# A change to a kernel

A Trainium2 kernel in Tile for eight cores. Each change is traced through the code before it is run; then its result is given, and at the end why.

## The inputs

From the reference program:

~~~python
kernel_name = 'mk_decoder_preln_d1_seqx_r8_b1c0e4'
~~~

The reference program's inputs, by name, type and shape, before any split over the cores:

~~~text
x: bfloat16 [16, 128, 256]
ctx_2048: bfloat16 [16, 128, 256]
L0_attn_W_qkv: bfloat16 [256, 768]
L0_attn_b_qkv: bfloat16 [768]
L0_attn_W_out: bfloat16 [256, 256]
L0_attn_b_out: bfloat16 [256]
L0_xattn_Wh: bfloat16 [2, 128, 128]
L0_xattn_wg_w: bfloat16 [256, 256]
L0_xattn_wo_w: bfloat16 [256, 256]
L0_xattn_gn_gamma: bfloat16 [256]
L0_xattn_gn_beta: bfloat16 [256]
L0_ffn_W_up: bfloat16 [256, 256]
L0_ffn_W_down: bfloat16 [256, 256]
L0_ffn_W_gate: bfloat16 [8, 256]
L0_ffn_W_expert: bfloat16 [256, 256]
~~~

## The kernel

This version passes the check below.

~~~python
import numpy as np
import ml_dtypes
from concourse import bass, mybir
from concourse.libnrt import PhysicalAddress, logical_to_physical_core_id
from concourse.kernels.custom_comms.operand import get_peer_info
BF = mybir.dt.bfloat16
F32 = mybir.dt.float32
ALU = mybir.AluOpType
ACTF = mybir.ActivationFunctionType
AX = mybir.AxisListType
N_CORES = 8
NEG = -1e30
def input_shard_spec():
    quad = ("core_b", "hbm")
    return {"x": (quad, "core_a", None), "ctx_2048": (quad, None, None)}
def _constants():
    p = np.arange(128)
    k = np.arange(64)
    ident = np.eye(128)
    mask = np.where(k[None, :] <= (p % 64)[:, None], 0.0, NEG)
    par = np.stack([(p // 16) % 2 == 0, (p // 16) % 2 == 1], axis=1).astype(np.float64)
    blob = np.concatenate([ident, -ident, mask, par], axis=1).astype(ml_dtypes.bfloat16)
    gam = 1.0 - 2.0 ** (-5.0 - np.arange(2, dtype=np.float64))
    idx = np.arange(128, dtype=np.float64)
    expo = idx[None, :] - idx[:, None]
    D = np.where(expo[None] <= 0, gam[:, None, None] ** expo[None], 0.0)
    Dn = D / np.sqrt(D.sum(axis=-1))[:, None, :] / np.sqrt(128.0)
    per = [Dn[:, 64 * w : 64 * w + 64, :].reshape(128, 128) for w in range(2)]
    dn = np.concatenate([per[r // 4] for r in range(N_CORES)], axis=0).astype(np.float32)
    return blob, np.ascontiguousarray(dn)
def _pa(arm, logical):
    at = PhysicalAddress.from_phys(logical_to_physical_core_id(logical))
    return PhysicalAddress(arm.pa.node_id, at.rid, at.pnc)
def _bc(ap, n):
    return ap.unsqueeze(2).to_broadcast([ap.shape[0], ap.shape[1], n])
def _bm(ap, n):
    return ap.unsqueeze(1).to_broadcast([ap.shape[0], n, ap.shape[1]])
def kernel(tc, ins, outs):
    nc = tc.nc
    out = outs[0]
    blob, dn = _constants()
    c_blob = nc.inline_tensor(blob, name="c_blob")
    c_dn = nc.inline_tensor(dn, name="c_dn")
    V, A, P, T, S = nc.vector, nc.scalar, nc.gpsimd, nc.tensor, nc.sync
    ET = mybir.EngineType
    with tc.sbuf_pool(name="sb", bufs=1) as sb, tc.psum_pool(name="psr", bufs=8) as psr:
        def bank(name, cols=512, dt=F32):
            return psr.tile([128, cols], dt, name=name, tag="r")
        def tbank(name):
            return bank(name, 1024, BF)
        def sbt(name, shape, dt=BF):
            return sb.tile(shape, dt, name=name)
        def mm(o, l, r, start=False):
            T.matmul(o, lhsT=l, rhs=r, start=start, stop=True, skip_group_check=True)
        def w_tile(key):
            return sbt(key, [128, 2, 256])
        def w_load(eng, w, key):
            eng.dma_start(out=w[:, :, 0:256], in_=ins[key].rearrange("(k p) n -> p k n", p=128))
        x = sbt("x", [128, 2, 256])
        cst = sbt("cst", [128, 322])
        ident, negid, mask = cst[:, 0:128], cst[:, 128:256], cst[:, 256:320]
        wqkv = sbt("wqkv", [128, 2, 768])
        brow = sbt("brow", [128, 256])
        ctx = sbt("ctx", [128, 4, 256])
        wh = sbt("wh", [128, 2, 128])
        wout, wo, wg = w_tile("L0_attn_W_out"), w_tile("L0_xattn_wo_w"), w_tile("L0_xattn_wg_w")
        wup, wdn = w_tile("L0_ffn_W_up"), w_tile("L0_ffn_W_down")
        wex = sbt("wex", [128, 2, 256])
        wgt = sbt("wgt", [128, 2, 8])
        wgate = sbt("wgate", [128, 256])
        rows = sbt("rows", [128, 768])
        rows2 = sbt("rows2", [128, 128])
        bvb = sbt("bvb", [128, 2])
        vcf = sbt("vcf", [128, 4], F32)
        dnt = sbt("dnt", [128, 128], F32)
        ones = sbt("ones", [128, 512])
        eps = sbt("eps", [128, 2], F32)
        vbd = sbt("vbd", [128, 4, 8, 34])
        parf = sbt("parf", [128, 2], F32)
        ev = sbt("ev", [128, 3, 128])
        fin = sbt("fin", [128, 16, 256])
        bsrc = ins["L0_attn_b_qkv"]
        V.memset(ones[:], 1.0)
        V.memset(rows2[:], 0.0)
        V.memset(wgate[:], 0.0)
        P.memset(rows[:], 0.0)
        P.memset(brow[:], 0.0)
        P.dma_start(out=rows[0:1, :], in_=bsrc[:].unsqueeze(0))
        P.dma_start(out=brow[0:1, :], in_=ins["L0_attn_b_out"][:].unsqueeze(0))
        qkv_src = ins["L0_attn_W_qkv"].rearrange("(k p) n -> p k n", p=128)
        xv = ins["x"].rearrange("(t b) s f -> t (b s) f", b=2)
        S.dma_start(out=x[:, 0, :], in_=xv[0])
        A.dma_start(out=x[:, 1, :], in_=xv[1])
        S.dma_start(out=cst[:], in_=c_blob[:, :])
        S.dma_start(out=wqkv[:, :, 0:512], in_=qkv_src[:, :, 0:512])
        S.dma_start(out=wqkv[:, :, 512:768], in_=qkv_src[:, :, 512:768])
        w_load(S, wout, "L0_attn_W_out")
        S.dma_start(out=ctx[:], in_=ins["ctx_2048"].rearrange("b p f -> p b f"))
        S.dma_start(out=wh[:], in_=ins["L0_xattn_Wh"].rearrange("h d e -> d h e"))
        w_load(S, wo, "L0_xattn_wo_w")
        S.dma_start(out=rows2[0:2, :], in_=ins["L0_xattn_gn_gamma"].rearrange("(c p) -> c p", p=128))
        S.dma_start(out=rows2[2:4, :], in_=ins["L0_xattn_gn_beta"].rearrange("(c p) -> c p", p=128))
        w_load(S, wup, "L0_ffn_W_up")
        w_load(S, wdn, "L0_ffn_W_down")
        w_load(S, wg, "L0_xattn_wg_w")
        S.dma_start(out=wgate[0:8, :], in_=ins["L0_ffn_W_gate"][:, :])
        w_load(S, wex, "L0_ffn_W_expert")
        pid = nc.sync.partition_id()
        S.dma_start(out=dnt[:], in_=c_dn[bass.ds(pid * 128, 128), :])
        P.memset(fin[:], 0.0)
        with (
            tc.collective(replica_groups=[list(range(N_CORES))], shared_outs=[ev[:], fin[:]], sems=5) as cc,
            tc.manual_schedule(engines={ET.PE, ET.Activation, ET.DVE, ET.Pool}),
        ):
            A.preload_act_table_set("natural_log_exp_and_others")
            V.memset(eps[:, 0:1], 1e-5)
            V.memset(eps[:, 1:2], 1e-3)
            V.memset(vbd[:], 0.0)
            V.memset(vbd[0:64, :, :, 16:17], 1.0)
            V.memset(vbd[64:128, :, :, 33:34], 1.0)
            def warm(n, dep=None):
                wb = bank("warm")
                for _ in range(n):
                    l = ones[:, 0:128] if dep is None else dep
                    mm(wb[:], l, ones[:], True)
            warm(5)
            def rsqrt(o, var, e, scale=1.0):
                A.activation(out=o, in_=var, func=ACTF.Ln, bias=eps[:, e : e + 1], scale=scale)
                A.activation(out=o, in_=o, func=ACTF.Exp, scale=-0.5)
            def stats(src):
                st = sb.tile([128, 6], F32, name="st", tag="st", bufs=4)
                V.bn_stats(out=st[:], in_=src)
                mv = sb.tile([128, 2], F32, name="mv", tag="mv", bufs=4)
                V.bn_aggr(out=mv[:], in_=st[:])
                return mv
            def std(mv):
                rs = sb.tile([128, 1], F32, name="rs", tag="rs", bufs=4)
                rsqrt(rs[:], mv[:, 1:2], 0)
                return rs
            def norm(dst, src, mv, rs):
                V.tensor_scalar(out=dst, in0=src, scalar1=mv[:, 0:1], scalar2=rs[:], op0=ALU.subtract, op1=ALU.mult)
            def tr2(src, name):
                ps = tbank(name)
                for k in range(2):
                    T.transpose(ps[:, 128 * k : 128 * k + 128], src[:, 128 * k : 128 * k + 128], ident)
                return ps[:, 0:256].rearrange("p (k n) -> p k n", k=2)
            xn = [sbt(f"xn{t}", [128, 256]) for t in range(2)]
            xnt = sbt("xnt", [128, 2, 256])
            mv0 = stats(x[:, 0, :])
            rs0 = std(mv0)
            mv1 = stats(x[:, 1, :])
            rs1 = std(mv1)
            norm(xn[0][:], x[:, 0, :], mv0, rs0)
            norm(xn[1][:], x[:, 1, :], mv1, rs1)
            ss = [bank(f"S{j}") for j in range(4)]
            def mask_add(j, start=False):
                mm(ss[j][:].rearrange("p (g n) -> p g n", g=8), ident, _bm(mask, 8), start)
            mask_add(0, True)
            mask_add(1, True)
            wjk = sbt("wjk", [128, 256])
            wsum = sbt("wsum", [128, 4], F32)
            nwm = sbt("nwm", [128, 4], F32)
            woutc = sbt("woutc", [128, 2, 256])
            sel = sbt("sel", [128, 64])
            def row_sums(w_, c):
                for k in range(2):
                    A.activation(out=wjk[:], in_=w_[:, k, :], func=ACTF.Copy, accum_out=wsum[:, c + k : c + k + 1])
                P.tensor_scalar(out=nwm[:, c : c + 2], in0=wsum[:, c : c + 2], scalar1=-1.0 / 256, scalar2=1.0, op0=ALU.mult, op1=ALU.mult)
            row_sums(wout, 0)
            for k in range(2):
                P.tensor_scalar(out=woutc[:, k, :], in0=wout[:, k, :], scalar1=nwm[:, k : k + 1], scalar2=1.0, op0=ALU.add, op1=ALU.mult)
            P.tensor_tensor(out=sel[:], in0=ident[:, 0:64], in1=ident[:, 64:128], op=ALU.add)
            xbc = sbt("xbc", [128, 2, 256])
            brepc = sbt("brepc", [128, 256])
            nb = sbt("nb", [128, 1], F32)
            for t, mv_ in ((0, mv0), (1, mv1)):
                P.tensor_scalar(out=xbc[:, t, :], in0=x[:, t, :], scalar1=mv_[:, 0:1], scalar2=1.0, op0=ALU.subtract, op1=ALU.mult)
            t0 = tr2(xn[0], "xnt0")
            V.tensor_copy(out=xnt[:, :, 0:128], in_=t0)
            t1 = tr2(xn[1], "xnt1")
            V.tensor_copy(out=xnt[:, :, 128:256], in_=t1)
            bps = bank("bps")
            for k in range(2):
                mm(bps[:, k : k + 1], rows[:, 512 + 128 * k : 640 + 128 * k], ones[:, 0:1], k == 0)
            V.tensor_copy(out=bvb[:], in_=bps[:, 0:2])
            V.tensor_copy(out=parf[:], in_=cst[:, 320:322])
            qb = bank("Q")
            for f in range(2):
                mm(qb[:, 256 * f : 256 * f + 256], rows[:, 128 * f : 128 * f + 128], ones[:, 0:256], f == 0)
            qt = [sbt(f"qt{f}", [128, 256]) for f in range(2)]
            kk = sbt("kk", [128, 2, 2, 256])
            kb = [bank(f"K{f}") for f in range(2)]
            for f in range(2):
                for k in range(2):
                    mm(kb[f][:, 0:256], wqkv[:, k, 256 + 128 * f : 384 + 128 * f], xnt[:, k, :], k == 0)
            for f in range(2):
                for k in range(2):
                    mm(qb[:, 256 * f : 256 * f + 256], wqkv[:, k, 128 * f : 128 * f + 128], xnt[:, k, :])
            def k_dve(f, e):
                V.tensor_scalar(out=kk[:, e, f, :], in0=kb[f][:, 0:256], scalar1=parf[:, e : e + 1], scalar2=None, op0=ALU.mult)
            A.activation(out=kk[:, 1, 1, :], in_=kb[1][:, 0:256], func=ACTF.Copy, scale=parf[:, 1:2])
            k_dve(0, 0)
            k_dve(0, 1)
            k_dve(1, 0)
            for f in range(2):
                A.copy(out=qt[f][:], in_=qb[:, 256 * f : 256 * f + 256])
            vps = bank("V")
            wv = wqkv[:, :, 512:768].rearrange("p k (c e d) -> p k c e d", e=2, d=16)
            for g in range(4):
                for k in range(2):
                    for e in range(2):
                        mm(
                            vps[64 * e : 64 * e + 64, 128 * g : 128 * g + 128].rearrange("p (c d) -> p c d", c=8),
                            xnt[:, k, 64 * g : 64 * g + 64],
                            wv[:, k, :, e, :],
                            k == 0,
                        )
            for f in range(2):
                for t in range(2):
                    for j in range(4):
                        for bb in range(2):
                            r = slice(32 * j, 32 * j + 32)
                            c = slice(128 * t + 64 * bb, 128 * t + 64 * bb + 64)
                            g = 128 * (2 * t + f)
                            mm(
                                ss[j][64 * bb : 64 * bb + 64, g : g + 128].rearrange("p (e n) -> p e n", e=2),
                                qt[f][r, c],
                                kk[r, :, f, c],
                                f == 0 and t == 0 and j >= 2,
                            )
            for e in range(2):
                r = slice(64 * e, 64 * e + 64)
                A.copy(out=vbd[r, :, :, 17 * e : 17 * e + 16], in_=vps[r].rearrange("p (g c d) -> p g c d", g=4, c=8))
            es, ets, etp, os_ = [], [], [], []
            def etr(j):
                ps = tbank(f"ET{j}")
                for g in range(4):
                    T.transpose(ps[:, 128 * g : 128 * g + 128], es[j][:, 128 * g : 128 * g + 128], ident)
                etp.append(ps)
            def eev(j):
                et = [sb.tile([128, 256], BF, name=f"et{t}", tag="et", bufs=8) for t in range(2)]
                for t in range(2):
                    V.tensor_copy(out=et[t][:], in_=etp[j][:, 256 * t : 256 * t + 256])
                ets.append(et)
            def pv(j, t):
                for f in range(2):
                    for bb in range(2):
                        pr = 4 * f + j
                        mm(
                            os_[t][64 * bb : 64 * bb + 64, 34 * pr : 34 * pr + 34],
                            ets[j][t][:, 128 * f + 64 * bb : 128 * f + 64 * bb + 64],
                            vbd[:, 2 * t + bb, pr, :],
                            True,
                        )
            for j in (2, 3):
                mask_add(j)
            cps = tbank("cps")
            for i in range(8):
                T.transpose(cps[:, 128 * i : 128 * i + 128], ctx[:, i // 2, 128 * (i % 2) : 128 * (i % 2) + 128], ident)
            xb = [bank(f"xb{t}") for t in range(2)]
            xbv = [xb[t][:, 0:256] for t in range(2)]
            brep = sbt("brep", [128, 256])
            def seed(t):
                mm(xbv[t], ident, x[:, t, :], True)
                mm(xbv[t], ident, brep[:])
            def soft_max(j):
                m = sb.tile([128, 8], BF, name="m", tag="m", bufs=4)
                sv = ss[j][:].rearrange("p (g n) -> p g n", g=8)
                V.tensor_reduce(out=m[:], in_=sv, op=ALU.max, axis=AX.X)
                mm(sv, negid, _bc(m[:], 64))
            def soft_exp(j):
                e = sb.tile([128, 512], BF, name="e", tag="e", bufs=4)
                A.activation(out=e[:], in_=ss[j][:], func=ACTF.Exp, scale=0.25)
                es.append(e)
            row_sums(wo, 2)
            soft_max(0)
            soft_exp(0)
            sps = xb[1][:, 256:512]
            mm(sps, ones[:, 0:128], brow[:], True)
            for k in range(2):
                mm(sps, bvb[:, k : k + 1].to_broadcast([128, 128]), wout[:, k, :])
            soft_max(1)
            soft_exp(1)
            wps = tbank("whT")
            T.transpose(wps[:, 0:128], rows2[:, :], ident)
            for h in range(2):
                T.transpose(wps[:, 128 + 128 * h : 256 + 128 * h], wh[:, h, :], ident)
            soft_max(2)
            soft_exp(2)
            etr(0)
            soft_max(3)
            soft_exp(3)
            wht = sbt("wht", [128, 2, 128])
            V.tensor_copy(out=wht[:], in_=wps[:, 128:384].rearrange("p (h n) -> p h n", h=2))
            V.tensor_copy(out=vcf[:], in_=wps[:, 0:4])
            etr(1)
            gps = xb[0][:, 256:512]
            wrp = xb[1][:, 0:2]
            for h in range(2):
                mm(gps[:, 128 * h : 128 * h + 128], wht[:, h, :], wht[:, h, :], h == 0)
                mm(wrp[:, h : h + 1], wht[:, h, :], ones[:, 0:1], h == 0)
            eev(0)
            etr(2)
            eev(1)
            etr(3)
            eev(2)
            eev(3)
            ctxt = sbt("ctxt", [128, 4, 2, 128])
            cpv = cps[:].rearrange("p (b h n) -> p b h n", b=4, h=2)
            gm = sbt("gm", [128, 2, 128])
            bsum = sbt("bsum", [128, 1], F32)
            A.activation(out=brep[:], in_=sps, func=ACTF.Copy, accum_out=bsum[:])
            A.copy(out=gm[:], in_=gps[:, 0:256].rearrange("p (h n) -> p h n", h=2))
            wr = sbt("wr", [128, 2])
            A.activation(out=wr[:], in_=wrp[:, 0:2], func=ACTF.Copy, scale=-1.0 / 256)
            for i in range(2):
                A.copy(out=ctxt[:, 2 * i : 2 * i + 2], in_=cpv[:, 2 * i : 2 * i + 2])
            os_ += [bank(f"O{t}") for t in range(2)]
            for j in range(4):
                for t in range(2):
                    pv(j, t)
            for t in range(2):
                seed(t)
            P.tensor_scalar(out=nb[:], in0=bsum[:], scalar1=-1.0 / 256, scalar2=1.0, op0=ALU.mult, op1=ALU.mult)
            P.tensor_scalar(out=brepc[:], in0=brep[:], scalar1=nb[:], scalar2=1.0, op0=ALU.add, op1=ALU.mult)
            for t in range(2):
                P.tensor_tensor(out=xbc[:, t, :], in0=xbc[:, t, :], in1=brepc[:], op=ALU.add)
            wgc, wbc, wgo, wbo = [sbt(n, [128, 2, 256]) for n in ("wgc", "wbc", "wgo", "wbo")]
            for w_, c0, cen in ((wbc, 2, True), (wgc, 0, True), (wbo, 2, False), (wgo, 0, False)):
                for k in range(2):
                    sc = vcf[:, c0 + k : c0 + k + 1]
                    if cen:
                        P.tensor_scalar(out=w_[:, k, :], in0=wo[:, k, :], scalar1=nwm[:, 2 + k : 3 + k], scalar2=sc, op0=ALU.add, op1=ALU.mult)
                    else:
                        P.tensor_scalar(out=w_[:, k, :], in0=wo[:, k, :], scalar1=sc, scalar2=1.0, op0=ALU.mult, op1=ALU.mult)
            at = [sbt(f"at{t}", [128, 256]) for t in range(2)]
            att = [sbt(f"att{t}", [128, 2, 128]) for t in range(2)]
            ovs = [os_[t][:, 0:272].rearrange("p (h d) -> p h d", h=16) for t in range(2)]
            rsum = [sbt(f"rsum{t}", [128, 16], F32) for t in range(2)]
            hps = [bank(f"H{h}") for h in range(2)]
            hh = [sbt(f"hh{h}", [128, 4, 128]) for h in range(2)]
            for t in range(2):
                V.reciprocal(out=rsum[t][:], in_=ovs[t][:, :, 16])
            for t in range(2):
                V.tensor_tensor(
                    out=at[t][:].rearrange("p (h d) -> p h d", h=16), in0=ovs[t][:, :, 0:16], in1=_bc(rsum[t][:], 16), op=ALU.mult
                )
            def hmm(h):
                mm(hps[h][:].rearrange("p (b n) -> p b n", b=4), gm[:, h, :], ctxt[:, :, h, :], True)
                A.copy(out=hh[h][:], in_=hps[h][:].rearrange("p (b n) -> p b n", b=4))
            hmm(0)
            x1v = []
            def x1_seed(t):
                x1v.append(bank(f"x1{t}")[:, 0:256].rearrange("p (k n) -> p k n", k=2))
                for k in range(2):
                    mm(x1v[t][:, k, :], xbc[:, t, 128 * k : 128 * k + 128], ident, k == 0)
            V.tensor_copy(out=att[0][:], in_=tr2(at[0], "att0"))
            x1_seed(0)
            V.tensor_copy(out=att[1][:], in_=tr2(at[1], "att1"))
            hmm(1)
            x1t = [sbt(f"x1t{t}", [128, 2, 128]) for t in range(2)]
            for t in range(2):
                for k in range(2):
                    mm(xbv[t], att[t][:, k, :], wout[:, k, :])
                if t == 1:
                    x1_seed(1)
                for k in range(2):
                    for k2 in range(2):
                        mm(x1v[t][:, k, :], woutc[:, k2, 128 * k : 128 * k + 128], att[t][:, k2, :])
            pt = [sbt(f"pt{t}", [128, 2, 128]) for t in range(2)]
            ptp = [bank(f"pt{t}") for t in range(2)]
            def scores(t):
                for h in range(2):
                    for bb in range(2):
                        mm(ptp[t][64 * bb : 64 * bb + 64, 128 * h : 128 * h + 128], x1t[t][:, h, 64 * bb : 64 * bb + 64], hh[h][:, 2 * t + bb, :], True)
            dgs = [sbt(f"dgs{t}", [128, 64]) for t in range(2)]
            dg = [sbt(f"dg{t}", [128, 128]) for t in range(2)]
            mv, rs = [None, None], [None, None]
            mv[0] = stats(xbv[0])
            A.copy(out=x1t[0][:], in_=x1v[0])
            scores(0)
            rs[0] = sb.tile([128, 1], F32, name="rs", tag="rs", bufs=4)
            rs[1] = sb.tile([128, 1], F32, name="rs", tag="rs", bufs=4)
            A.activation(out=rs[0][:], in_=mv[0][:, 1:2], func=ACTF.Ln, bias=eps[:, 0:1])
            mv[1] = stats(xbv[1])
            A.copy(out=x1t[1][:], in_=x1v[1])
            wupt = sbt("wupt", [128, 2, 256])
            wdnt = sbt("wdnt", [128, 2, 256])
            def wtr(src):
                wps = tbank("wT")
                for kd in range(2):
                    for ob in range(2):
                        c = 256 * kd + 128 * ob
                        T.transpose(wps[:, c : c + 128], src[:, ob, 128 * kd : 128 * kd + 128], ident)
                return wps[:, 0:512].rearrange("p (k n) -> p k n", k=2)
            wdn_ps = wtr(wdn)
            scores(1)
            A.activation(out=rs[0][:], in_=rs[0][:], func=ACTF.Exp, scale=-0.5)
            rsqrt(rs[1][:], mv[1][:, 1:2], 0)
            V.tensor_copy(out=pt[0][:], in_=ptp[0][:, 0:256].rearrange("p (h n) -> p h n", h=2))
            A.copy(out=pt[1][:], in_=ptp[1][:, 0:256].rearrange("p (h n) -> p h n", h=2))
            for t in range(2):
                V.tensor_scalar(out=dgs[t][:], in0=sel[:], scalar1=rs[t][:], scalar2=None, op0=ALU.mult)
            vw = sbt("vw", [128, 4, 2, 128])
            vb = sbt("vb", [128, 8])
            vbp = ptp[0][:, 256:264]
            def v_mm(b2):
                p_ = bank(f"vw{b2}")
                for b in (2 * b2, 2 * b2 + 1):
                    for h in range(2):
                        i = 2 * (b % 2) + h
                        mm(p_[:, 128 * i : 128 * i + 128], ctxt[:, b, h, :], wh[:, h, :], True)
                        mm(vbp[:, 2 * b + h : 2 * b + h + 1], ctxt[:, b, h, :], wr[:, h : h + 1], True)
                return p_[:].rearrange("p (b h n) -> p b h n", b=2, h=2)
            vw0p = v_mm(0)
            A.copy(out=vw[:, 0:2], in_=vw0p)
            A.copy(out=wdnt[:], in_=wdn_ps)
            pp = bank("pp")
            for t in range(2):
                if t == 1:
                    gt_ps = tbank("gT")
                    for kd in range(2):
                        T.transpose(gt_ps[:, 128 * kd : 128 * kd + 128], wgate[:, 128 * kd : 128 * kd + 128], ident)
                for h in range(2):
                    mm(pp[64 * h : 64 * h + 64, 0:128], dgs[t][:], pt[t][:, h, :], t == 0)
            for t in range(2):
                V.tensor_scalar(out=dg[t][:], in0=ident, scalar1=rs[t][:], scalar2=None, op0=ALU.mult)
            pm = sbt("pm", [128, 128])
            V.tensor_tensor(out=pm[:], in0=pp[:, 0:128], in1=dnt[:], op=ALU.mult)
            for arm in tc.SwitchCoreId([ET.Pool], n=128):
                base = arm.logical - arm.logical % N_CORES
                rank = arm.logical % N_CORES
                q, w = rank % 4, rank // 4
                for d in (2, 1, 3):
                    peer = get_peer_info(arm.pa, _pa(arm, base + (q + d) % 4 + 4 * w))
                    cc.remote_dma(
                        ev[:, d - 1, :],
                        pm[:],
                        remote_sem=cc.sems[0],
                        pid=peer.peer_pid,
                        routing_id=peer.peer_routing_id,
                        dma_engine_mask=peer.peer_dma_mask,
                    )
                froms = [get_peer_info(_pa(arm, base + (q - d) % 4 + 4 * w), arm.pa) for d in (1, 2, 3)]
                cc.wait_inc(cc.sems[0], sum(f.peer_dma_mask.bit_count() for f in froms), acquire=[ev[:]])
            V.tensor_copy(out=wgt[:], in_=gt_ps[:, 0:256].rearrange("p (k n) -> p k n", k=2)[:, :, 0:8])
            rg = sbt("rg", [128, 2, 256])
            gps = bank("gate")
            def gate(eb):
                for t in range(2):
                    for k in range(2):
                        c = 256 * eb + 128 * t
                        mm(gps[:, c : c + 128], wg[:, k, 128 * eb : 128 * eb + 128], x1t[t][:, k, :], eb == 0 and t == 0 and k == 0)
            gate(0)
            rbp = bank("rb")
            rb2 = sbt("rb2", [128, 256], F32)
            for t in range(2):
                mm(rbp[:, 128 * t : 128 * t + 128], ones[:, 0:128], dg[t][:], t == 0)
            gate(1)
            V.tensor_copy(out=rb2[:], in_=rbp[:, 0:256])
            V.scalar_tensor_tensor(
                out=rg[:], in0=gps[:].rearrange("p (k n) -> p k n", k=2), scalar=0.0, in1=_bm(rb2[:], 2), op0=ALU.max, op1=ALU.mult
            )
            vw1p = v_mm(1)
            V.tensor_copy(out=vb[:], in_=vbp)
            A.copy(out=vw[:, 2:4], in_=vw1p)
            xcp = bank("xcp")
            xcv = xcp[:].rearrange("p (t k n) -> p t k n", t=2, k=2)
            for t in range(2):
                mm(xcv[:, t, :, :], ident, x1t[t][:], t == 0)
            ps = bank("A")
            mm(ps[:, 0:128], pm[:], ident, True)
            V.tensor_copy(out=wupt[:], in_=wtr(wup))
            for r in range(3):
                mm(ps[:, 0:128], ev[:, r, :], ident)
            aabs = sbt("aabs", [128, 128])
            amat = sbt("amat", [128, 2, 64])
            A.activation(out=aabs[:], in_=ps[:, 0:128], func=ACTF.Abs)
            V.tensor_scalar(out=amat[:].rearrange("p h n -> p (h n)"), in0=aabs[:], scalar1=1.0, scalar2=None, op0=ALU.max)
            xct = sbt("xct", [128, 2, 2, 128])
            rgv = rg[:].rearrange("p e (t n) -> p e t n", t=2)
            for k in range(2):
                for eb in range(2):
                    mm(xcv[:, :, k, :], wbc[:, eb, 128 * k : 128 * k + 128], rgv[:, eb, :, :])
            V.tensor_copy(out=xct[:], in_=xcv)
            def res_beta(t):
                for eb in range(2):
                    mm(xbv[t], rg[:, eb, 128 * t : 128 * t + 128], wbo[:, eb, :])
            ot = [[bank(f"ot{t}{eb}") for eb in range(2)] for t in range(2)]
            for t in range(2):
                for eb in range(2):
                    for bb in range(2):
                        b = 2 * t + bb
                        o = ot[t][eb][:, 64 * bb : 64 * bb + 64]
                        mm(o, vw[:, b, eb, :], amat[:, eb, :], bb == 0)
                        for h in range(2):
                            mm(o, vb[:, 2 * b + h : 2 * b + h + 1].to_broadcast([128, 128]), amat[:, h, :])
            z = [sbt(f"z{t}", [128, 2, 128]) for t in range(2)]
            zr = [sbt(f"zr{t}", [128, 2, 128]) for t in range(2)]
            sq = [sbt(f"sq{t}", [128, 2, 128]) for t in range(2)]
            rb = [sbt(f"rb{t}", [128, 128], F32) for t in range(2)]
            rt = [sbt(f"rt{t}", [128, 2, 128]) for t in range(2)]
            jk = sbt("jk", [128, 256])
            v3 = sbt("v3", [128, 2], F32)
            r3 = sbt("r3", [128, 2], F32)
            ru = [sbt(f"ru{t}", [128, 2, 128]) for t in range(2)]
            gt = [sbt(f"gt{t}", [128, 16], F32) for t in range(2)]
            y = [sbt(f"y{t}", [128, 256], F32) for t in range(2)]
            res = [sbt(f"res{t}", [128, 256]) for t in range(2)]
            x3 = [sbt(f"x3{t}", [128, 256], F32) for t in range(2)]
            vp = []
            def square(t, eb):
                o = ot[t][eb][:, 0:128]
                A.activation(out=sq[t][:, eb, :], in_=o, func=ACTF.Square)
                V.tensor_tensor(out=z[t][:, eb, :], in0=o, in1=rg[:, eb, 128 * t : 128 * t + 128], op=ALU.mult)
            def var(t):
                vp.append(bank(f"var{t}")[:, 0:128])
                for eb in range(2):
                    mm(vp[t], ones[:, 0:128], sq[t][:, eb, :], eb == 0)
                rsqrt(rb[t][:], vp[t], 1, 1.0 / 256)
            def proj(t):
                p3v.append(bank(f"p3{t}")[:, 0:256].rearrange("p (k n) -> p k n", k=2))
                for eb in range(2):
                    for k in range(2):
                        mm(p3v[t][:, k, :], wgc[:, eb, 128 * k : 128 * k + 128], z[t][:, eb, :], eb == 0 and k == 0)
            def res_ret(t):
                for eb in range(2):
                    mm(xbv[t], zr[t][:, eb, :], wgo[:, eb, :])
            for t in range(2):
                for eb in range(2):
                    square(t, eb)
            ups, exs, lgs, upv, xcb, p3v = [], [], [], [], [], []
            def new_up(t):
                ups.append(bank(f"up{t}"))
                upv.append(ups[t][:, 0:256].rearrange("p (k n) -> p k n", k=2))
            def new_ex(t):
                exs.append(bank(f"ex{t}"))
                lgs.append(exs[t][:, 256:272])
            def new_cen(t):
                xcb.append(bank(f"xcb{t}"))
            def lg(t, v):
                for k in range(2):
                    mm(lgs[t][:, 0:8], v[:, k, :], wgt[:, k, :])
            def up(t, v, start=False):
                for ob in range(2):
                    for k in range(2):
                        mm(ups[t][:, 128 * ob : 128 * ob + 128], wupt[:, k, 128 * ob : 128 * ob + 128], v[:, k, :], start and ob == 0 and k == 0)
            def ex(t, v, start=False):
                for k in range(2):
                    mm(exs[t][:, 0:256], v[:, k, :], wex[:, k, :], start and k == 0)
            def cen(t, v, start=False):
                for k in range(2):
                    mm(xcb[t][:, 128 * k : 128 * k + 128], v[:, k, :], ident, start and k == 0)
            xc = [xct[:, t, :, :] for t in range(2)]
            var(0)
            new_up(0)
            up(0, xc[0], True)
            proj(0)
            var(1)
            new_cen(0)
            cen(0, xc[0], True)
            proj(1)
            new_ex(0)
            ex(0, xc[0], True)
            lg(0, xc[0])
            x3t1 = sbt("x3t1", [128, 2, 128])
            rbv = [_bm(rb[t][:], 2) for t in range(2)]
            for t in range(2):
                V.tensor_tensor(out=rt[t][:], in0=p3v[t], in1=rbv[t], op=ALU.mult)
                P.tensor_tensor(out=zr[t][:], in0=z[t][:], in1=rbv[t], op=ALU.mult)
            def exp3(t):
                A.activation(out=r3[:, t : t + 1], in_=r3[:, t : t + 1], func=ACTF.Exp, scale=-0.5)
            def down(t):
                for ob in range(2):
                    mm(ups[t][:, 256:512], ru[t][:, ob, :], wdnt[:, ob, :])
            def gate_m(t):
                V.max(out=gt[t][:, 0:8], in_=lgs[t][:, 0:8])
            def gate_s(t):
                g = gt[t]
                V.tensor_scalar(out=g[:, 8:10], in0=g[:, 0:2], scalar1=g[:, 0:1], scalar2=None, op0=ALU.subtract)
            def gate_e(t):
                g = gt[t]
                A.activation(out=g[:, 13:15], in_=g[:, 8:10], func=ACTF.Exp, scale=r3[:, t : t + 1], accum_out=g[:, 10:11])
            def gate_r(t):
                V.reciprocal(out=gt[t][:, 11:12], in_=gt[t][:, 10:11])
            def gate_c(t):
                g = gt[t]
                V.scalar_tensor_tensor(
                    out=g[:, 12:13], in0=g[:, 10:11], scalar=g[:, 11:12], in1=r3[:, t : t + 1], op0=ALU.mult, op1=ALU.mult
                )
            def add_down(t):
                V.scalar_tensor_tensor(out=y[t][:], in0=ups[t][:, 256:512], scalar=r3[:, t : t + 1], in1=x3[t][:], op0=ALU.mult, op1=ALU.add)
            def add_ex(t):
                V.scalar_tensor_tensor(out=res[t][:], in0=exs[t][:, 0:256], scalar=gt[t][:, 12:13], in1=y[t][:], op0=ALU.mult, op1=ALU.add)
            cen(0, rt[0])
            lg(0, rt[0])
            up(0, rt[0])
            res_beta(0)
            res_ret(0)
            new_cen(1)
            new_up(1)
            new_ex(1)
            def square3(t):
                A.activation(out=jk[:], in_=xcb[t][:, 0:256], func=ACTF.Square, accum_out=v3[:, t : t + 1])
            def ln3(t):
                A.activation(out=r3[:, t : t + 1], in_=v3[:, t : t + 1], func=ACTF.Ln, bias=eps[:, 0:1], scale=1.0 / 256)
            square3(0)
            gate_m(0)
            V.tensor_tensor(out=x3t1[:], in0=rt[1][:], in1=xc[1], op=ALU.add)
            V.tensor_scalar(out=ru[0][:], in0=upv[0], scalar1=0.0, scalar2=None, op0=ALU.max)
            gate_s(0)
            V.tensor_copy(out=x3[0][:], in_=xbv[0])
            cen(1, x3t1, True)
            up(1, x3t1, True)
            down(0)
            for k in range(2):
                mm(lgs[1][:, 0:8], x3t1[:, k, :], wgt[:, k, :], k == 0)
            ex(0, rt[0])
            res_beta(1)
            res_ret(1)
            ln3(0)
            exp3(0)
            gate_e(0)
            square3(1)
            A.activation(out=ru[1][:], in_=upv[1], func=ACTF.Relu)
            ln3(1)
            exp3(1)
            A.copy(out=x3[1][:], in_=xbv[1])
            gate_r(0)
            add_down(0)
            gate_m(1)
            gate_c(0)
            gate_s(1)
            add_ex(0)
            down(1)
            ex(1, x3t1)
            gate_e(1)
            add_down(1)
            gate_r(1)
            gate_c(1)
            add_ex(1)
            for arm in tc.SwitchCoreId([ET.Pool], n=128):
                base = arm.logical - arm.logical % N_CORES
                rank = arm.logical % N_CORES
                root = _pa(arm, base)
                peer = get_peer_info(arm.pa, root)
                q, w = rank % 4, rank // 4
                for t in range(2):
                    for bb in range(2):
                        cc.remote_dma(
                            fin[64 * w : 64 * w + 64, 4 * q + 2 * t + bb, :],
                            res[t][64 * bb : 64 * bb + 64, :],
                            remote_sem=cc.sems[1 + 2 * t + bb],
                            pid=peer.peer_pid,
                            routing_id=peer.peer_routing_id,
                            dma_engine_mask=peer.peer_dma_mask,
                        )
                if rank == 0:
                    counts = [get_peer_info(_pa(arm, base + r), root).peer_dma_mask.bit_count() for r in range(N_CORES)]
                    fv = fin[:].rearrange("p (q b) f -> b p q f", q=4)
                    for i in range(4):
                        cc.wait_inc(cc.sems[1 + i], sum(counts), acquire=[fv[i]])
        ov = out.rearrange("(q b) s f -> b s q f", b=4)
        fv = fin[:].rearrange("p (q b) f -> b p q f", q=4)
        for i in range(4):
            S.dma_start(out=ov[i], in_=fv[i])
~~~

## The check

Each version is built for the chip and then run in the instruction-level simulator with its race detector on. The run must end, and the outputs must be finite and agree with the reference within bounds. A version can fail by a data race, a semaphore race, a deadlock, NaN or inf, wrong values, a read of memory that it has not written, or a refusal by the build. The simulator fills memory that was never written with NaN and refuses most reads of bytes that still belong to an earlier tile. Tile gives a tile its slot at its first write; tiles of one tag take their slots in the order in which the code first writes them, while other ready work may be reordered; a deadlock over slots is found when the kernel is built.

## Change 1, to the kernel above

~~~diff
--- before.py
+++ after.py
@@ -417,10 +417,6 @@
             A.copy(out=wdnt[:], in_=wdn_ps)
             pp = bank("pp")
             for t in range(2):
-                if t == 1:
-                    gt_ps = tbank("gT")
-                    for kd in range(2):
-                        T.transpose(gt_ps[:, 128 * kd : 128 * kd + 128], wgate[:, 128 * kd : 128 * kd + 128], ident)
                 for h in range(2):
                     mm(pp[64 * h : 64 * h + 64, 0:128], dgs[t][:], pt[t][:, h, :], t == 0)
             for t in range(2):
@@ -443,7 +439,6 @@
                     )
                 froms = [get_peer_info(_pa(arm, base + (q - d) % 4 + 4 * w), arm.pa) for d in (1, 2, 3)]
                 cc.wait_inc(cc.sems[0], sum(f.peer_dma_mask.bit_count() for f in froms), acquire=[ev[:]])
-            V.tensor_copy(out=wgt[:], in_=gt_ps[:, 0:256].rearrange("p (k n) -> p k n", k=2)[:, :, 0:8])
             rg = sbt("rg", [128, 2, 256])
             gps = bank("gate")
             def gate(eb):
@@ -470,9 +465,13 @@
                 mm(xcv[:, t, :, :], ident, x1t[t][:], t == 0)
             ps = bank("A")
             mm(ps[:, 0:128], pm[:], ident, True)
-            V.tensor_copy(out=wupt[:], in_=wtr(wup))
+            gt_ps = tbank("gT")
+            for kd in range(2):
+                T.transpose(gt_ps[:, 128 * kd : 128 * kd + 128], wgate[:, 128 * kd : 128 * kd + 128], ident)
+            V.tensor_copy(out=wgt[:], in_=gt_ps[:, 0:256].rearrange("p (k n) -> p k n", k=2)[:, :, 0:8])
             for r in range(3):
                 mm(ps[:, 0:128], ev[:, r, :], ident)
+            V.tensor_copy(out=wupt[:], in_=wtr(wup))
             aabs = sbt("aabs", [128, 128])
             amat = sbt("amat", [128, 2, 64])
             A.activation(out=aabs[:], in_=ps[:, 0:128], func=ACTF.Abs)
@@ -662,5 +661,10 @@
                         cc.wait_inc(cc.sems[1 + i], sum(counts), acquire=[fv[i]])
         ov = out.rearrange("(q b) s f -> b s q f", b=4)
         fv = fin[:].rearrange("p (q b) f -> b p q f", q=4)
-        for i in range(4):
-            S.dma_start(out=ov[i], in_=fv[i])
+        for t in range(2):
+            A.dma_start(out=out[2 * t : 2 * t + 2, 0:64, :], in_=res[t][:].rearrange("(b s) f -> b s f", b=2))
+        for t in range(2):
+            for i in (2 * t, 2 * t + 1):
+                S.dma_start(out=ov[i][:, 1:4, :], in_=fv[i][:, 1:4, :])
+            b = slice(2 * t, 2 * t + 2)
+            A.dma_start(out=out[b, 64:128, :].rearrange("b s f -> s b f"), in_=fin[64:128, b, :])
~~~

### Trace

1. The diff, hunk by hunk.
 - Hunk 1: the `gT` bank (tag "r", 8 slots) and its two PE transposes leave the `pp` loop.
 - Hunk 2: the DVE copy into `wgt` leaves its place after the Pool exchange.
 - Hunk 3: both return after `mm(ps[:, 0:128], pm[:], ident, True)`. The `wtr(wup)` transposes and the copy into `wupt` move behind the three `ev` matmuls.
 - Hunk 4: the four `S.dma_start(out=ov[i], in_=fv[i])` become two Activation-queue DMAs from `res[t]`, four SP DMAs restricted to `[:, 1:4, :]`, and two Activation-queue DMAs from `fin[64:128, b, :]`.

2. Hunk 1, the `pp` group. The matmuls are t=0 h=0 (start, partitions 0:64), t=0 h=1 (start, 64:128), then t=1 without start. The two halves are different quadrants, so neither start clears the other's bits. The transposes wrote another bank, so their removal leaves the accumulation intact. No wait that another instruction needs goes with them, because Tile derives waits from each access. Closed.

3. Hunk 2: does any line read `wgt` before its new write? Its readers are in `lg(t, v)`, first called as `lg(0, xc[0])`, and in the explicit `mm(lgs[1]...)`. Both come after `xct`, which is written after the new copy of `wgt`. `gt_ps` is read only by that copy, and the name is bound just above it. The source `wgate` is memset in full and loaded in rows 0:8 long before. Columns 0:8 of each 128-column block are written by the transposes. Closed by the position of `xct`.

4. Hunk 3, slots: can the new order of first writes block? The order is now pp, gate, rb, vw1, xcp, A, gT, wT, ot00, ot01, ot10, ot11, var0 and so on. When gT is first written, the tiles that may still be held include xb0, xb1, ptp0 (through `vbp`), gate, rb, vw1, xcp and A, and these alone make eight. All four stand earlier in the DVE and Activation programs than anything that needs gT, and none needs a later PE instruction. No cycle arises there.

5. The next slots. wT comes with xb0, xb1, xcp, A and gT held, six tiles in all. gT ends at the `wgt` copy, which needs only its transposes. The four `ot` banks then make at most ten tiles by name: xb0, xb1, xcp, A, gT, wT and the four. A ends at `aabs`, gT at `wgt`, wT at `wupt` and xcp at `xct`. DVE runs wgt, wupt, amat, xct in that order. The PE work these need is the `ev` matmuls, the wT transposes and the `xcv` matmuls, all before the first `ot` matmul. No cycle here either.

6. Cross-engine order: PE now waits on `ev` before the wT transposes. `ev` comes from the Pool exchange, which needs `pm` on each core. `pm` depends on `pp` and `dnt` only, so nothing needed for the exchange stands behind the wait on any core. DVE's `wupt` copy waits for PE, and `amat` follows it. Activation's `aabs` needs only the `ev` matmuls. Does `wupt` still precede its reader? `up(0, xc[0], True)` is far later. The open group in bank A is not disturbed, since the Trainium skill's PSUM page limits a clear to the written bank. Closed.

7. Hunk 4, coverage. `out` is indexed (4q+b, s, f). On rank 0, q=0 and w=0, so the original put `res[t][64*bb : 64*bb+64]` into `fin[0:64, 2t+bb]`, hence `out[2t+bb, 0:64]`. The new DMA from `res[t]` writes `out[2t:2t+2, 0:64]` with b=bb, the same data. The SP DMAs write q=1..3, all s: batches 4..15. The last pair writes `out[0:2]` and `out[2:4]` at s 64:128 from `fin[64:128, 0:2]` and `[2:4]`, rank 4's data. All regions are disjoint and complete. On other ranks `out` formerly held zeros from the memset, and that passed, so those copies do not decide the result.

8. Ordering of hunk 4. `res[t]` is written by `add_ex(t)` on DVE, and Tile orders the DMA behind it. The remote DMA also reads `res`, and two reads do not conflict. The reads of `fin[64:128, b, :]` for b=0..3 lie inside `fv[0..3]`, each acquired by `cc.wait_inc(cc.sems[1 + i], ...)`. No semaphore count changes, because the self-sends remain.

9. Legality. `fin` is read with partition leading, 64 partitions, 2 by 256 elements, while DRAM carries the permuted view. All are bfloat16, so HWDGE needs no cast. `res[t][:].rearrange("(b s) f -> b s f", b=2)` is different: dim 0 steps 64 partitions, count 2, and dim 1 steps one partition, count 64. The Trainium skill's DMA page says an SBUF-side pattern whose later dimension steps partitions builds but mis-addresses on the chip. Would this one reach the queue in that form? The two dims are exactly the split of 128 adjacent partitions, so they fold back to one dim of 128; the printed lines do not show whether the lowering folds them. In flat indexing, the values are the right ones. This stays open as a risk of wrong values.

10. Weighing: the PSUM move closes on the release order of steps 4 and 5, and the output coverage is exact. The riskiest new access is the split-partition read of `res[t]`. By its flat addresses it reads bytes that `add_ex(t)` wrote, and its dims merge into the legal 128-partition form. The forecast leans to a pass, with that operand as the main doubt.

Verdict before the run: it passes the check (chance of passing: 62 in 100).

### Result

The version read memory that it had not written, or went out of bounds.

~~~text
concourse.bass_interp.WorkerFailure: Worker process crashed during simulation: 1 (exit code 1), 2 (exit code 1), 3 (exit code 1), 4 (exit code 1), 5 (exit code 1), 6 (exit code 1), 7 (exit code 1), 8 (exit code 1)
Worker 1 raised ValueError: res0_1172: access pattern [[16384, 2], [1, 16384]] at element offset 0, with 2-byte elements, spans bytes [0, 32768) of each partition, counted from the tensor's first byte there, but the tensor's bytes there are [0, 512). On trn2 a run past the end does not wrap into the next partition: it lands on whatever is allocated after the tensor in the same one. Keep the access inside the tensor, or allocate one tensor that covers the whole range
(The other workers' errors are in this exception's `raised`, and on stderr.)
~~~

## Trying a fix

Step 9 of the trace named this operand. In `res0_1172`, the leading `[16384, 2]` is 64 rows of 256 elements, and `[1, 16384]` holds the folded `s` and `f`. As a run inside one partition it needs 32768 bytes, where `res[t]` has 512. Here each 64-partition half gets its own DMA.

~~~diff
--- before.py
+++ after.py
@@ -663,5 +663,6 @@
         fv = fin[:].rearrange("p (q b) f -> b p q f", q=4)
         for t in range(2):
-            A.dma_start(out=out[2 * t : 2 * t + 2, 0:64, :], in_=res[t][:].rearrange("(b s) f -> b s f", b=2))
+            for bb in range(2):
+                A.dma_start(out=out[2 * t + bb, 0:64, :], in_=res[t][64 * bb : 64 * bb + 64, :])
         for t in range(2):
             for i in (2 * t, 2 * t + 1):
~~~

Each `res[t]` source now has 64 partitions of 256 elements, the slice the remote DMA already uses, and lands in `out[2 * t + bb, 0:64, :]`. The `fin` sources lead with the partition, so the slip is not repeated there. The direct copies rise from two to four, with disjoint destinations. What could still show is a hidden fault: ranks other than 0 now write `res` where zeros stood, or the moved PSUM tiles. Both look harmless, so a pass is likely. Chance of passing: 87 in 100.

The patched version passed the check.

The pass confirms that one DMA per 64-partition half removes the refused access and that the moved PSUM tiles and rewritten stores also pass as a whole; no hunk was tested alone, and the patched version was not run on a chip. The patch cures the fault with no added wait. It gives up only the single transfer per `t`, so four direct copies replace two. The printed `fin` sources need no such mending.

## Why change 1 failed

The rule that decides the case is that dim 0 alone chooses the partitions of an SBUF operand, and every later dim steps inside one partition's row. It comes from the Trainium skill's DMA page, which states, as measured on trn2, that a pattern running past its tensor's end reads whatever is allocated after it in the same partition. A chip would so read wrong bytes. Before the change, `res[t]` left only through slices such as `res[t][64 * bb : 64 * bb + 64, :]`, with the partition leading.

The trace in hindsight. Step 9 reached the operand and the rule, then went wrong at "they fold back to one dim of 128". The printed pattern `[[16384, 2], [1, 16384]]` keeps b as a dim of its own. What is contiguous on both sides, in flat indexing, is s with f. "In flat indexing, the values are the right ones" is the reading that the rule rejects, and step 10 rested its pass on the "legal 128-partition form".

The rule and the shapes were enough to forecast a failure at this operand. Steps 4 and 5 on the slots and step 7 on the coverage hold, and the patched version, which keeps those changes, passed.

To carry over. When a DMA's SBUF operand is a rearranged tile, check that only dim 0 steps partitions. A split such as `(b s) f -> b s f` puts partition steps in a later dim, so its run must be compared in bytes with the tile's row rather than trusted to fold back.
